# A change to a kernel

A Trainium2 kernel in raw Bass. Each change is traced through the code before it is run; then its result is given, and at the end why.

## The inputs

From the reference program:

~~~python
kernel_name = 'mk_perceiver_d2_seqx_r8_4ee678'
~~~

The reference program's inputs, by name, type and shape:

~~~text
x: float32 [2, 128, 128]
ctx_1024: float32 [2, 2048, 128]
L0_xattn_Wq: float32 [128, 128]
L0_xattn_bq: float32 [128]
L0_xattn_Wk: float32 [128, 128]
L0_xattn_bk: float32 [128]
L0_xattn_Wv: float32 [128, 128]
L0_xattn_bv: float32 [128]
L0_xattn_Wo: float32 [128, 128]
L0_xattn_bo: float32 [128]
L0_attn_Wq: float32 [128, 128]
L0_attn_Wk: float32 [128, 128]
L0_attn_Wv: float32 [128, 128]
L0_attn_Wb: float32 [16, 128]
L0_attn_bb: float32 [16]
L0_attn_Wo: float32 [128, 128]
L0_attn_bo: float32 [128]
L0_attn_scale: float32 [128]
L0_ffn_signatures_raw: float32 [64, 128]
L0_ffn_knot_values: float32 [8]
L0_ffn_temperature: float32 [1]
L0_ffn_compress_w1: float32 [128, 32]
L0_ffn_compress_b1: float32 [32]
L0_ffn_compress_w2: float32 [32, 2]
L0_ffn_compress_b2: float32 [2]
L0_ffn_spline_w1: float32 [64, 2, 16]
L0_ffn_spline_b1: float32 [64, 16]
L0_ffn_spline_w2: float32 [64, 16, 1]
L0_ffn_spline_b2: float32 [64, 1]
L0_ffn_directions: float32 [64, 128]
L0_ffn_norm_gamma: float32 [128]
L0_ffn_norm_beta: float32 [128]
L0_ffn_output_scale: float32 [1]
L1_xattn_Wq: float32 [128, 128]
L1_xattn_Wkv: float32 [128, 256]
L1_attn_Wq: float32 [1024, 128]
L1_attn_Wk: float32 [1024, 128]
L1_attn_Wv: float32 [1024, 128]
L1_attn_Wa: float32 [1024, 128]
L1_attn_ba: float32 [1024]
L1_attn_Wb: float32 [16, 128]
L1_attn_bb: float32 [16]
L1_attn_Wg: float32 [1024, 128]
L1_attn_Wo: float32 [128, 1024]
L1_attn_qcw: float32 [1024, 1, 4]
L1_attn_qcb: float32 [1024]
L1_attn_kcw: float32 [1024, 1, 4]
L1_attn_kcb: float32 [1024]
L1_attn_vcw: float32 [1024, 1, 4]
L1_attn_vcb: float32 [1024]
L1_attn_ln_w: float32 [64]
L1_attn_ln_b: float32 [64]
L1_ffn_Wg: float32 [128, 8]
L1_ffn_We: float32 [8, 128, 128]
L1_ffn_be: float32 [8, 128]
~~~

## The kernel

This version passes the check below. Parts that the changes do not touch are left out, as marked.

~~~python
from contextlib import ExitStack
import concourse.bass as bass
from concourse import mybir
ALU = mybir.AluOpType
ACT = mybir.ActivationFunctionType
F32 = mybir.dt.float32
BF16 = mybir.dt.bfloat16
I32 = mybir.dt.int32
AX_X = mybir.AxisListType.X
ARENA2 = 15680
P = 128
B = 2
SK = 2048
H = 16
NG = 8
KT = SK // P
PARTS_Q = (1, 2, 1, 2, 3, 1)
PARTS_K = (1, 1, 2, 2, 1, 3)
# ... lines 19 to 33 left out
WA1S, WA1S_N = columns(("b", P), ("qcw", 32), ("qcb", 8), ("kcw", 32), ("kcb", 8), ("vcw", 32), ("vcb", 8),
                       ("lnw", 8), ("lnb", 8), ("ba", 8), ("bb", 1))
WF1, WF1_N = columns(("g", 8), ("e", 1024), ("be", P))
def perceiver_kernel(nc, ins, out):
    with ExitStack() as ctx:
        def sb(name, shape, dt=F32):
            return ctx.enter_context(nc.sbuf_tensor(name, shape, dt))
        def sem(name):
            return ctx.enter_context(nc.semaphore(name))
        cst = sb("cst", [P, C_N])
        ident = cst[:, C["ident"]]
        X = sb("X", [P, B, P])
        XN = sb("XN", [P, B, P])
        XT = sb("XT", [P, B * P])
# ... lines 48 to 53 left out
        wa1s = sb("wa1s", [P, WA1S_N])
# ... lines 55 to 57 left out
        banks = ctx.enter_context(nc.psum_tensor("banks", [P, 8, 512], F32))
        arena = sb("arena", [P, 16384])
        arena2 = sb("arena2", [P, ARENA2])
        Kst = arena[:, :].bitcast(BF16).rearrange("p (pair k) -> p pair k", pair=8)
# ... lines 62 to 65 left out
            return arena2[:, at[0] - n:at[0]]
        V0 = take(B * KT * 144 + 32)
        Kpart = {n: take(B * SK // 2).bitcast(BF16) for n in (1, 2, 3)}
        Kres = take(1024).rearrange("p (n k) -> p n k", n=2)
# ... lines 70 to 75 stand in the diff
        mrow = sb("mrow", [P, NG, 4, 2], BF16)
        OT = sb("OT", [P, 2, P])
        att = sb("att", [P, B, P])
# ... lines 79 to 89 stand in the diff
        rot = take(512).rearrange("p (b g d) -> p b g d", b=B, d=8)
        rot2 = take(512).rearrange("p (b g d) -> p b g d", b=B, d=8)
        va = take(B * H * 9).rearrange("p (b h e) -> p b h e", b=B, h=H)
        gate = take(96)
        decay = take(2 * P).rearrange("p (n t) -> p n t", n=2)
# ... lines 95 to 98 left out
        s.update({n: sem(n) for n in ("a0_proj", "a0_min", "a0_exp", "a0_z", "a0_ez", "a0_beta", "a0_betaT", "a0_cum",
# ... lines 100 to 117 left out
        s.update({n: sem(n) for n in ("f0_sig", "f0_knots", "f0_ones", "f0_scores", "f0_exp", "f0_h", "f0_gelu", "f0_comp",
# ... lines 119 to 125 left out
        s.update({n: sem(n) for n in ("in_ctx", "x1_wqk", "x1_wqk_in", "x1_q", "x1_q_in", "x1_scores", "x1_max",
                                      "x1_probs", "x1_turned", "x1_turned_act", "x1_turned_dve", "x1_u", "x1_u_in",
                                      "x1_out")})
        CH = 16
        NC = P // CH
        EARLY = 13
        tri = lambda r: r * (r - 1) // 2
        wa1 = arena[:, 12288:16384]
        wgo = PT[:, :, :].rearrange("p n k -> p (n k)")
        kq = ctxT[:, :].rearrange("p (blk c b n t) -> p blk c b n t", blk=8, c=NC, b=B, n=2)
# ... lines 136 to 143 left out
        vb = take(2048).rearrange("p (b t i) -> p b t i", b=B, t=P)
        a1 = take(2048).rearrange("p (b t i) -> p b t i", b=B, t=P)
        pre = take(2 * NC * 17 * 8).rearrange("p (b c r i) -> p b c r i", b=B, c=NC, r=17)
        O1 = take(2048).rearrange("p (b t i) -> p b t i", b=B, t=P)
        D1all = take(3 * B * 136 * 8)
        D1 = [D1all[:, 2176 * n:2176 * (n + 1)].rearrange("p (b n i) -> p b n i", b=B, i=8)
              for n in (1, 2, 0)]
        nb = take(256).rearrange("p (b t) -> p b t", b=B)
# ... lines 152 to 163 left out
        Ap = early[:, 2304:2496].bitcast(BF16).rearrange("p (i part n) -> p part n i", i=8, part=3)
        Ares = Qf[:, 0, 0:128].rearrange("p (n i) -> p n i", i=8)
        AEt = early[0:48, 1280:1792].bitcast(BF16)
        Gp = arena[:, 12288:15360].bitcast(BF16).rearrange("p (x nt part h) -> p x nt part h", x=4, nt=32, part=3)
# ... lines 168 to 185 stand in the diff
                                      "a1_gq", "a1_kn", "a1_kn_in", "a1_gx", "a1_pre", "a1_ae", "a1_ae_in", "a1_abc",
                                      "a1_dk", "a1_wk", "a1_u", "a1_ou", "a1_o", "a1_xd", "a1_xdT", "a1_dut_act",
                                      "a1_dut_dve", "a1_ds", "a1_s", "a1_sadd", "a1_sk", "a1_skn_act", "a1_skT",
                                      "a1_skT_read")})
# ... lines 190 to 197 left out
        s.update({n: sem(n) for n in ("f1_psum", "f1_shift", "f1_exp", "f1_gates", "f1_gatesT_in")})
        class Count:
            def __init__(self, eng, name):
                self.eng, self.sem, self.n = eng, s[name], 0
            def link(self, ins):
                self.mark(ins)
                self.settle()
            def mark(self, ins):
                self.n += 1
                ins.then_inc(self.sem, 1)
            def settle(self):
                self.eng.wait_ge(self.sem, self.n)
        @block.sync
        def _(sp):
            sp.dma_start(X[:, :, :], ins["x"].rearrange("p (b d) -> p b d", b=B)).then_inc(s["in_x"], 16)
            sp.dma_start(cst[:, :], ins["const"]).then_inc(s["in_const"], 16)
            sp.dma_start(wx0[:, :], ins["w_x0"]).then_inc(s["in_wx0"], 16)
            for i in range(4):
                sp.dma_start(ctxT[:, 1024 * i:1024 * (i + 1)], ins["ctxT"][:, 1024 * i:1024 * (i + 1)]
# ... lines 217 to 239 stand in the diff
            sp.dma_start(ctxN.rearrange("p t d -> p (t d)"), ins["ctx"]).then_inc(s["in_ctx"], 16)
            sp.dma_start(wa1, ins["w_a1"][:, 0:4096]).then_inc(s["in_wa1"], 16)
            sp.dma_start(wgo, ins["w_a1"][:, 4096:6144]).then_inc(s["in_wa1"], 16)
            sp.wait_ge(s["out_done"], 1)
            sp.dma_start(out.rearrange("b t d -> t b d"), X[:, :, :]).then_inc(s["stored"], 16)
            sp.wait_ge(s["stored"], 16)
        @block.gpsimd
        def _(pool):
            pool.memset(V0[:, B * KT * 144:], 1.0)
            pool.memset(V0[:, 0:B * KT * 144].rearrange("p (n e) -> p n e", e=9)[:, :, 8:9], 1.0).then_inc(s["vones_done"], 1)
            for c in range(8):
                pool.wait_ge(s["k2_done"], c + 1)
                pool.tensor_tensor(Kpart[3][:, 512 * c:512 * (c + 1)], Kres[:, c % 2, :],
                                   Kpart[2][:, 512 * c:512 * (c + 1)], ALU.subtract).then_inc(s["k3_done"], 1)
            psteps = Count(pool, "pool_steps")
            plink = psteps.link
# ... lines 256 to 265 left out
            for j in range(2, 8):
                plink(pool.tensor_tensor(total, total, tiles[:, :, j], ALU.add))
            plink(pool.tensor_scalar(up[:, 0:8], total, 0.0, None, ALU.is_gt))
            plink(pool.tensor_scalar(up[:, 8:16], total, 0.0, None, ALU.is_lt))
            pool.tensor_tensor(sig[:, 0:8], up[:, 0:8], up[:, 8:16], ALU.subtract).then_inc(s["f0_sig"], 1)
            pool.wait_ge(s["f0_sig"], 1)
            plink(pool.tensor_tensor(dknot[:, 0:7], wf0[:, WF0["knots"]][:, 1:8], wf0[:, WF0["knots"]][:, 0:7],
# ... lines 273 to 299 stand in the diff
            for r in range(CH):
                i = pool.tensor_tensor(prec[:, :, r + 1, :], prec[:, :, r, :], a1c[:, :, r, :], ALU.mult)
                if r < CH - 1:
                    plink(i)
            i.then_inc(s["a1_pre"], 1)
            pool.wait_ge(s["a1_pre"], 1)
            whole = prec[:, :, CH, :]
            plink(pool.tensor_copy(Ap[:, 0], whole))
            plink(pool.tensor_tensor(Ares, whole, Ap[:, 0], ALU.subtract))
            plink(pool.tensor_copy(Ap[:, 1], Ares))
            plink(pool.tensor_tensor(Ap[:, 2], Ares, Ap[:, 1], ALU.subtract))
# ... lines 311 to 335 stand in the diff
                i = weigh_q(0, r)
            plink(i)
            for c in range(NC):
                rows = lambda r: D1[c % 3][:, :, tri(r + 1):tri(r + 1) + r + 1, :]
                pool.wait_ge(s["a1_u"], c + 1)
                if c < NC - 1:
# ... lines 342 to 356 left out
                for r in range(1, CH + 1):
                    last = None
                    if c + 2 < NC and r >= 2:
                        last = decay(c + 2, r)
                        if r == CH:
                            last.then_inc(s["a1_dk"], 1)
# ... lines 363 to 368 left out
                if c + 2 < NC:
                    pool.wait_ge(s["a1_dk"], c + 3)
# ... lines 371 to 373 left out
        def _(pe):
            pe.wait_ge(s["in_const"], 16)
            pe.wait_ge(s["in_wx0"], 16)
            def transpose_xn(n):
                pe.wait_ge(s["xn_ready"], n + 1)
                for b in range(B):
                    ins_ = pe.transpose(banks[:, 7, P * b:P * (b + 1)], XN[:, b, :], ident)
                ins_.then_inc(s["xT_psum"], 1)
                pe.wait_ge(s["xT_ready"], n + 1)
            transpose_xn(0)
            pe.matmul(banks[:, 6, 0:256], wx0[:, WX0["q"]], XT[:, :], start=True, stop=True).then_inc(s["q_psum"], 1)
            for c in range(8):
                pe.wait_ge(in_ctxT[c // 2], 16)
                if c >= 2:
                    pe.wait_ge(s["k1_done"], c - 1)
                    pe.wait_ge(s["kres_done"], c - 1)
                pe.matmul(banks[:, c % 2, :], wx0[:, WX0["k"]], ctxT[:, 512 * c:512 * (c + 1)], start=True, stop=True
                          ).then_inc(s["k_psum"], 1)
# ... lines 392 to 398 left out
                m.then_inc(s["v_psum"], 1)
            def max_score(n):
                g, r = divmod(n, 16)
                b, hg = divmod(g, 4)
# ... lines 403 to 409 stand in the diff
                              Kst[0:STACK, h // 2, SK * b + 512 * c:SK * b + 512 * (c + 1)], start=True, stop=True)
                if n % 2:
                    m.then_inc(s["max_scores"], 1)
            def turn_max(g):
# ... lines 414 to 420 left out
            def score(n):
                g, k = divmod(n, KT)
                b, hg = divmod(g, 4)
# ... lines 424 to 427 left out
                for i in range(2):
                    pair = 2 * hg + i
# ... lines 430 to 433 left out
            def weigh(n):
                g, k = divmod(n, KT)
                b, hg = divmod(g, 4)
# ... lines 437 to 444 left out
            def turn_out(g):
                pe.wait_ge(s["o_copied"], g + 1)
                pe.wait_ge(s["mrow_in"], min(g + 2, NG))
# ... lines 448 to 453 left out
            pe.wait_ge(s["q_parts"], 1)
# ... lines 455 to 472 left out
            def turn_att(n):
                if n == 0:
                    pe.wait_ge(s["o_normed"], NG)
# ... lines 476 to 493 left out
            pe.transpose(banks[:, 6, P:P + 32], decay[0:32, 1, :], ident[0:32, 0:32]).then_inc(s["a0_cumT"], 1)
# ... lines 495 to 501 left out
            for c in range(8):
                b, hg = divmod(c, 4)
# ... lines 504 to 509 left out
            for c in range(8):
                b, hg = divmod(c, 4)
# ... lines 512 to 525 left out
            pe.matmul(banks[0:32, 2, 0:256], wf0[:, WF0["cw1"]], XT[:, :], start=True, stop=True).then_inc(s["f0_h"], 1)
# ... lines 527 to 546 left out
            pe.matmul(banks[:, 6, 0:256], wqk[:, :], XT[:, :], start=True, stop=True).then_inc(s["x1_q"], 1)
# ... lines 548 to 570 left out
                m = pe.matmul(banks[:, 4 * b + 1, 0:P], u1T[:, P * b:P * (b + 1)], wx1[:, WX1["v"]], start=True, stop=True)
                m.then_inc(s["x1_out"], 1)
            transpose_xn(4)
            pe.wait_ge(s["in_wa1"], 32)
# ... lines 575 to 639 stand in the diff
                            for hp in range(2):
                                i = pe.matmul(banks[64 * hp:64 * hp + 64, 4 + b, 64 * blk:64 * blk + 64],
                                              kN[rows, P * blk + 64 * hp:P * blk + 64 * hp + 64],
                                              DUt[rows, 512 * hp + 64 * blk:512 * hp + 64 * blk + 64],
                                              start=True, stop=True)
                    i.then_inc(s["a1_ds"], 1)
                    for b in range(B):
                        for hp in range(2):
                            n = 8 * (NC * b + c)
                            i = pe.matmul(banks[64 * hp:64 * hp + 64, 2 + b, :],
                                          lanes[:, n:n + 1].to_broadcast([48, 64]),
# ... lines 651 to 659 stand in the diff
                                         kq[:, blk, c, :, :, :].rearrange("p b n t -> p (b n t)"), ident)
                    i.then_inc(s["a1_kn"], 1)
                pe.wait_ge(s["a1_kn_in"], 3 * c + 2)
                for blk in range(8):
                    for hp in range(2):
                        for b in range(B):
                            pair = [kq[64 * hp:64 * hp + 64, blk, c + n, b, :, :].rearrange("p n t -> p (n t)")
                                    for n in range(2)]
# ... lines 668 to 673 stand in the diff
                        for hp in range(2):
                            for b in range(B):
                                q4 = 64 * hp + 32 * b
                                pe.matmul(banks[q4:q4 + 32, 0, 64 * blk:64 * blk + 64],
                                          kq[64 * hp:64 * hp + 64, blk, c + 1, b, :, :].rearrange("p n t -> p (n t)"),
                                          S1d[64 * hp:64 * hp + 64, b, 64 * blk:64 * blk + 64],
# ... lines 680 to 701 left out
                for i8 in range(8):
                    for hp in range(2):
                        half = slice(64 * hp, 64 * hp + 64)
# ... lines 705 to 708 left out
            pe.wait_ge(s["a1_o"], NC)
# ... lines 710 to 743 left out
        def _(act):
            def copy_xT(n):
                act.wait_ge(s["xT_psum"], n + 1)
                act.activation(XT[:, :], banks[:, 7, 0:256], ACT.Copy).then_inc(s["xT_ready"], 1)
            copy_xT(0)
            act.wait_ge(s["in_wx0"], 16)
            for c in range(8):
                act.wait_ge(s["k_psum"], c + 1)
                act.activation(Kpart[1][:, 512 * c:512 * (c + 1)], banks[:, c % 2, :], ACT.Identity,
                               bias=wx0[:, WX0["bk"]]).then_inc(s["k1_done"], 1)
            def copy_out(g):
# ... lines 755 to 757 left out
                act.activation(OT[:, g % 2, :], banks[:, 6, 0:P], ACT.Copy).then_inc(s["o_copied"], 1)
# ... lines 759 to 774 left out
            act.activation(gate[:, 32:64], gate[:, 0:32], ACT.Exp, scale=-1.0).then_inc(s["a0_ez"], 1)
# ... lines 776 to 784 left out
            act.activation(gates[:, :, :], banks[:, 0:2, 0:72], ACT.Exp, scale=dknot[:, 7:8]).then_inc(s["f0_exp"], 1)
# ... lines 786 to 794 left out
            act.activation(wqk[:, :], banks[:, 6, 0:P], ACT.Copy).then_inc(s["x1_wqk_in"], 1)
            copy_xT(3)
            act.wait_ge(s["x1_q"], 1)
            act.activation(q1T[:, :], banks[:, 6, 0:256], ACT.Copy, scale=float(P) ** -0.5).then_inc(s["x1_q_in"], 1)
# ... lines 799 to 803 left out
            for b in range(B):
                for c in (0, 2):
                    act.wait_ge(s["x1_turned"], 4 * b + c + 1)
                    act.activation(probs1T[:, b, 4 * c:4 * c + 4, :].rearrange("p t q -> p (t q)"),
                                   banks[:, 4 * b + c, :], ACT.Copy).then_inc(s["x1_turned_act"], 1)
            for b in range(B):
                act.wait_ge(s["x1_u"], b + 1)
                act.activation(u1T[:, P * b:P * (b + 1)], banks[:, 4 * b, 0:P], ACT.Copy).then_inc(s["x1_u_in"], 1)
            copy_xT(4)
            def sigmoid(m):
                act.wait_ge(s["a1_conv"], m + 1)
                if m >= 4:
# ... lines 816 to 823 stand in the diff
                elif name == "g":
                    if i >= 2:
                        act.wait_ge(s["a1_gate"], i - 1)
                        act.wait_ge(s["a1_gateb"], i - 1)
                    act.activation(gsig[:, i % 2, :], src, ACT.Sigmoid).then_inc(s["a1_lin"], 1)
# ... lines 829 to 834 stand in the diff
                        act.wait_ge(s["a1_silu"], m - 7)
                    act.activation(conv[m % 8], src, ACT.Identity, scale=wa1s[:, WA1S[name + "cw"]][:, 4 * i + 3:4 * i + 4],
                                   bias=wa1s[:, WA1S[name + "cb"]][:, i:i + 1]).then_inc(s["a1_lin"], 1)
# ... lines 838 to 842 left out
            for x in range(4):
                b, hp = divmod(x, 2)
                act.wait_ge(s["a1_gram"], b + 1)
                act.activation(Gp[:, 2 * b:2 * b + 2, :, 0, 8 * hp:8 * hp + 8],
                               banks[:, x, :].rearrange("p (c h nt) -> p c nt h", c=2, h=8), ACT.Copy
                               ).then_inc(s["a1_g1"], 1)
# ... lines 849 to 868 stand in the diff
                    act.activation(kN[:, 512 * half:512 * (half + 1)], banks[0:64, 7, :], ACT.Copy
                                   ).then_inc(s["a1_kn_in"], 1)
                act.wait_ge(s["a1_gx"], c + 1)
# ... lines 872 to 877 stand in the diff
                act.wait_ge(s["a1_sk"], c + 1)
                act.activation(SKn[:, :], banks[:, 0, :], ACT.Copy, scale=cst[:, C["q_scale"]]).then_inc(s["a1_skn_act"], 1)
            act.wait_ge(s["a1_cent"], 1)
            act.activation(Osq, O1, ACT.Square).then_inc(s["a1_sq"], 1)
# ... lines 882 to 885 left out
            act.activation(gatesT, banks[0:8, 5, 0:256], ACT.Copy).then_inc(s["f1_gatesT_in"], 1)
        @block.vector
        def _(dve):
# ... lines 889 to 917 left out
            dve.wait_ge(s["q_psum"], 1)
# ... lines 919 to 926 left out
                    i = dve.tensor_scalar(Qm[part][:, hh, :], P0, cst[:, C["half"]][:, hh:hh + 1], None, ALU.mult)
# ... lines 928 to 930 left out
            i.then_inc(s["q_parts"], 1)
            for c in range(8):
                cols = slice(512 * c, 512 * (c + 1))
                dve.wait_ge(s["k1_done"], c + 1)
                if c >= 2:
                    dve.wait_ge(s["k3_done"], c - 1)
                dve.scalar_tensor_tensor(Kres[:, c % 2, :], banks[:, c % 2, :], wx0[:, WX0["bk"]], Kpart[1][:, cols],
                                         ALU.add, ALU.subtract).then_inc(s["kres_done"], 1)
                dve.wait_ge(s["kres_done"], c + 1)
                dve.tensor_copy(Kpart[2][:, cols], Kres[:, c % 2, :]).then_inc(s["k2_done"], 1)
# ... lines 941 to 958 left out
            def place_max(g):
                b, hg = divmod(g, 4)
# ... lines 961 to 964 left out
            def normalise(g):
                b, hg = divmod(g, 4)
# ... lines 967 to 969 left out
                dve.tensor_tensor(att[:, b, 32 * hg:32 * (hg + 1)].rearrange("p (j e) -> p j e", j=4), o[:, :, 0:8],
                                  small[:, 36:40, None].to_broadcast([P, 4, 8]), ALU.mult).then_inc(s["o_normed"], 1)
# ... lines 972 to 986 left out
            dve.tensor_tensor(X[:, :, :].rearrange("p b d -> p (b d)"), X[:, :, :].rearrange("p b d -> p (b d)"),
                              work[:, 0:256], ALU.add).then_inc(s["x_ready"], 1)
            dve.wait_ge(s["x_ready"], 1)
# ... lines 990 to 992 left out
            dve.tensor_tensor(gate[:, 0:32].rearrange("p (b h) -> p b h", b=B), banks[:, 0:2, 384:400],
                              wa0[:, WA0["bb"]][:, None, :].to_broadcast([P, B, H]), ALU.add).then_inc(s["a0_z"], 1)
# ... lines 995 to 1032 left out
            for c in range(8):
                b, hg = divmod(c, 4)
# ... lines 1035 to 1047 left out
            pair = lambda a: a[:, None, :].to_broadcast([P, B, a.shape[1]])
# ... lines 1049 to 1059 left out
                i = dve.scalar_tensor_tensor(h2[:, b, :], hx[:, b, :], small[:, 44 + b:45 + b], wa0[:, WA0["scale"]],
                                             ALU.mult, ALU.mult)
# ... lines 1062 to 1077 left out
            for k in range(7):
                dst = gflat if k == 0 else seg[:, k, :]
# ... lines 1080 to 1151 left out
            for n, (name, i8) in enumerate(plan):
                if name == "b":
                    nbf = nb[:, :, :].rearrange("p b t -> p (b t)")
                    dve.wait_ge(s["a1_lin"], 1)
                    dve.tensor_scalar(nbf, nbf, -1.0 / 64, None, ALU.mult).then_inc(s["a1_beta"], 1)
                elif name == "g":
                    dve.wait_ge(s["a1_lin"], n + 1)
                    dve.tensor_scalar(gatew[:, :, :, i8], gsig[:, i8 % 2, :].rearrange("p (b t) -> p b t", b=B),
                                      wa1s[:, WA1S["lnw"]][:, i8:i8 + 1], None, ALU.mult).then_inc(s["a1_gate"], 1)
                elif n in convs[1::2]:
                    dve.wait_ge(s["a1_lin"], n + 1)
                    for k in (1, 2, 3):
# ... lines 1164 to 1184 stand in the diff
                if x >= 2:
                    dve.wait_ge(s["a1_g2"], x - 1)
                b, hp = divmod(x, 2)
                part = [Gp[:, 2 * b:2 * b + 2, :, n, 8 * hp:8 * hp + 8] for n in range(3)]
                dve.tensor_tensor(Gres[:, x % 2], banks[:, x, :].rearrange("p (c h nt) -> p c nt h", c=2, h=8),
                                  part[0], ALU.subtract).then_inc(s["a1_gres"], 1)
# ... lines 1191 to 1206 stand in the diff
                return dve.tensor_tensor(WK[:, :, r, 1:r + 1, :], D1[c % 3][:, :, tri(r):tri(r) + r, :],
                                         GK[:, :, c, r, 0:r, None].to_broadcast([P, B, r, 8]), ALU.mult)
            def sum_output(c, r):
                return dve.tensor_reduce(O1[:, :, CH * c + r, :],
                                         D1[c % 3][:, :, tri(r + 1):tri(r + 1) + r + 1, :].rearrange("p b s i -> p b i s"),
                                         AX_X, ALU.add)
            dve.wait_ge(s["a1_dk"], 1)
# ... lines 1214 to 1217 left out
            dve.wait_ge(s["a1_pre"], 2)
            link(dve.tensor_copy(WK[:, :, :, 0, :], vb[:, :, 0:CH, :]))
            sk = banks[:, 6, :].rearrange("p (i b n t) -> p n b t i", i=8, b=B, n=2)
            for c in range(NC):
# ... lines 1222 to 1267 left out
                if c < NC - 1:
                    dve.wait_ge(s["a1_dk"], c + 2)
# ... lines 1270 to 1286 left out
            dve.wait_ge(s["a1_ou"], 2 * NC)
# ... lines 1288 to 1290 left out
            dve.tensor_tensor(O1[:, :, t, :], O1[:, :, t, :], T1[(NC - 1) % 2], ALU.add).then_inc(s["a1_o"], 1)
            dve.wait_ge(s["a1_o"], NC)
            dve.wait_ge(s["a1_osum"], 1)
            lanes_of = lambda v: v.rearrange("p (b t) -> p b t", b=B)[:, :, :, None].to_broadcast([P, B, P, 8])
# ... lines 1295 to 1304 stand in the diff
            link(dve.tensor_tensor(Xf, Xf, banks[:, 2, 0:256], ALU.add))
            layer_norm(X, XN, s["xn_ready"])
            over8 = lambda v: v[:, :, None].to_broadcast([P, B, 8])
            dve.wait_ge(s["f1_psum"], 1)
# ... lines 1309 to 1340 left out
def _layout(inp):
# ... lines 1342 to 1356 left out
    half = ((t[:, None] // 8) % 2 == np.arange(2)[None, :]).astype(f)
    lanes = (t[:, None] % 16 == t[None, :] // 8).astype(f)
# ... lines 1359 to 1411 left out
~~~

## The check

Each version is built for the chip and then run in the instruction-level simulator with its race detector on. The run must end, and the outputs must be finite and agree with the reference within bounds. A version can fail by a data race, a semaphore race, a deadlock, NaN or inf, wrong values, a read of memory that it has not written, or a refusal by the build. The simulator fills memory that was never written with NaN and refuses most reads of bytes that still belong to an earlier tile. The race detector takes semaphore waits and drains, with what follows from them, as order. Queue order serves between TensorE's matmuls and transposes, except in the row-tile case below; on another engine it does not order a compute instruction's write after an earlier compute instruction's read, whatever the distance. It also counts as data races, when nothing orders them, two engines on one PSUM bank and 32-partition quadrant, reads included; two matmuls from different row tiles of one tiling mode into one bank and quadrant; and two Pool instructions in which different Q7 cores both read or both write the same 16 partitions, the cores being counted from each operand's start partition. A wait on an engine's compute instruction covers its earlier compute instructions. Most reads of SBUF or PSUM bytes last written under another tensor's name are refused, padding included.

## Change 1, to the kernel above

~~~diff
--- before.py
+++ after.py
@@ -70,6 +70,8 @@
         PT = sb("PT", [P, 4, 512])
         Qst = sb("Qst", [P, 8, 2, B, P], BF16)
         Qm = {n: work[:, 256 * (n - 1):256 * n].bitcast(BF16).rearrange("p (hh q) -> p hh q", hh=2) for n in (1, 2, 3)}
+        q_dram = nc.dram_tensor("q_parts_dram", (3, P, 512), BF16).ap()
+        k_dram = nc.dram_tensor("k_parts_dram", (3, P, B * SK), BF16).ap()
         Qf = sb("Qf", [P, 3, B * P])
         identb = sb("identb", [P, P], BF16)
         mx = sb("mx", [P, NG, 8])
@@ -79,11 +81,11 @@
         attT = sb("attT", [P, B, P])
         s = {n: sem(n) for n in (
             "in_x", "in_const", "in_wx0", "in_ones", "in_late", "in_wa1", "dve_steps", "pool_steps",
-            "xn_ready", "xT_psum", "xT_ready", "q_psum", "q_parts", "k_psum", "k1_done", "kres_done",
+            "xn_ready", "xT_psum", "xT_ready", "q_psum", "q_parts", "q_out", "k_out", "k_psum", "k1_done", "kres_done",
             "k2_done", "k3_done", "v_psum", "v_done", "vones_done", "max_scores", "max_read", "mrow_ready", "mrow_psum",
             "mrow_in", "scores", "probs", "pv", "o_copied", "oT_psum", "o_normed", "att_ready", "attT_psum",
             "attT_ready", "y_psum", "x_ready", "out_done", "stored")}
-        kst_in = [sem(f"kst_in{g}") for g in range(NG)]
+        kst_in = [sem(f"kst_in{n}") for n in range(5)]
         in_ctxT = [sem(f"in_ctxT{i}") for i in range(4)]
         block = ctx.enter_context(nc.Block())
         at[0] = 0
@@ -168,18 +170,26 @@
         Gres = arena[:, 15360:16384].rearrange("p (m c nt h) -> p m c nt h", m=2, c=2, h=8)
         Gh = arena2[0:48, GH0:GH0 + 4096].bitcast(BF16).rearrange("p (g n) -> p g n", g=16)
         lanes = sb("lanes", [48, P], BF16)
-        plan = [("b", 0)]
+        units = [[("b", 0)]]
         for i in range(8):
-            plan += [("k", i), ("q", i), ("a", i)]
+            units += [[("k", i), ("q", i)], [("g", i), ("a", i)]]
         for i in range(0, 8, 2):
-            plan += [("v", i), ("v", i + 1), ("g", i), ("g", i + 1)]
+            units += [[("v", i), ("v", i + 1)]]
+        plan = [item for unit in units for item in unit]
+        place = [(u, k) for u, unit in enumerate(units) for k in range(len(unit))]
         convs = [n for n, (name, i) in enumerate(plan) if name in "kqv"]
-        gate_at = [n for n, (name, i) in enumerate(plan) if name == "g"]
+        place_last = [n if k == len(units[u]) - 1 else n + 1 for n, (u, k) in enumerate(place)]
+        def product(n):
+            u, k = place[n]
+            return banks[:, (4, 5, 7)[u % 3], 256 * k:256 * (k + 1)]
         conv = [D1all[:, 256 * i:256 * (i + 1)] for i in range(8)]
         csig = D1all[:, 2048:3072].rearrange("p (n t) -> p n t", n=4)
         gsig = D1all[:, 3072:3584].rearrange("p (n t) -> p n t", n=2)
         gatew = arena[:, 2048:4096].rearrange("p (b t i) -> p b t i", b=B, t=P)
         gateb = D1all[:, 3584:4096].rearrange("p (n t) -> p n t", n=2)
+        def turned_gram(g):
+            return banks[:, :, :].bitcast(BF16)[0:48, (4, 5, 0, 1)[g % 4], :].rearrange(
+                "p (t m n s) -> p n t m s", t=8, m=4, n=2)[:, 0]
         s.update({n: sem(n) for n in ("a1_psum", "a1_lin", "a1_conv", "a1_sig", "a1_silu",
                                       "a1_beta", "a1_gate", "a1_gateb", "a1_gateb_used", "a1_osum", "a1_cent", "a1_sq", "a1_og", "a1_y", "a1_a", "a1_gram", "a1_g1", "a1_gres", "a1_g2", "a1_g3", "a1_gt", "a1_gt_dve",
                                       "a1_gt_act", "a1_bc", "a1_gk",
@@ -217,23 +227,42 @@
                              ).then_inc(in_ctxT[i], 16)
             sp.dma_start(Kst[STACK:STACK + 2, :, :],
                          ins["ones"][:, None, :].to_broadcast([2, 8, 4096])).then_inc(s["in_ones"], 16)
+            def q_part(part):
+                return Qm[part].rearrange("p hh q -> p (hh q)")
+            def gather(dst, scratch, part, pairs, cols):
+                return sp.dma_start(dst, scratch[part - 1].rearrange("(pair s) n -> s pair n", s=16)[:, pairs, cols])
             sp.wait_ge(s["q_parts"], 1)
-            for g in range(NG):
-                b, hg = divmod(g, 4)
-                for pair in (2 * hg, 2 * hg + 1):
+            for part in (1, 2, 3):
+                sp.dma_start(q_dram[part - 1], q_part(part)).then_inc(s["q_out"], 16)
+            for pair in (0, 1):
+                for r, part in enumerate(PARTS_Q):
+                    sp.dma_start(Qst[16 * r:16 * r + 16, pair, :, :, :].rearrange("p hh b q -> p (hh b q)"),
+                                 q_part(part)[16 * pair:16 * pair + 16]).then_inc(kst_in[0], 16)
+            sp.wait_ge(s["k2_done"], 4)
+            sp.wait_ge(s["k3_done"], 4)
+            sp.wait_ge(s["k1_done"], 4)
+            for pair in (0, 1):
+                for r, part in enumerate(PARTS_K):
+                    sp.dma_start(Kst[16 * r:16 * r + 16, pair, 0:SK], Kpart[part][16 * pair:16 * pair + 16, 0:SK]
+                                 ).then_inc(kst_in[0], 16)
+            for b in range(B):
+                keys = slice(SK * b, SK * (b + 1))
+                if b == 1:
+                    sp.wait_ge(s["k2_done"], 8)
+                    sp.wait_ge(s["k3_done"], 8)
+                    sp.wait_ge(s["k1_done"], 8)
+                for part in (1, 2, 3):
+                    sp.dma_start(k_dram[part - 1][:, keys], Kpart[part][:, keys]).then_inc(s["k_out"], 16)
+                if b == 0:
+                    sp.wait_ge(s["q_out"], 16 * 3)
                     for r, part in enumerate(PARTS_Q):
-                        if b == 0:
-                            sp.dma_start(Qst[16 * r:16 * r + 16, pair, :, :, :].rearrange("p hh b q -> p (hh b q)"),
-                                         Qm[part][16 * pair:16 * pair + 16].rearrange("p hh q -> p (hh q)")
-                                         ).then_inc(kst_in[g], 16)
-                if hg == 0:
-                    sp.wait_ge(s["k2_done"], 4 * (b + 1))
-                    sp.wait_ge(s["k3_done"], 4 * (b + 1))
-                    sp.wait_ge(s["k1_done"], 4 * (b + 1))
-                for pair in (2 * hg, 2 * hg + 1):
+                        gather(Qst[16 * r:16 * r + 16, 2:8, :, :, :].rearrange("p pair hh b q -> p pair (hh b q)"),
+                               q_dram, part, slice(2, 8), slice(0, 512)).then_inc(kst_in[1], 16)
+                sp.wait_ge(s["k_out"], 16 * 3 * (b + 1))
+                for first, last, n in ((2, 4, 1), (4, 8, 2)) if b == 0 else ((0, 4, 3), (4, 8, 4)):
                     for r, part in enumerate(PARTS_K):
-                        sp.dma_start(Kst[16 * r:16 * r + 16, pair, SK * b:SK * (b + 1)],
-                                     Kpart[part][16 * pair:16 * pair + 16, SK * b:SK * (b + 1)]).then_inc(kst_in[g], 16)
+                        gather(Kst[16 * r:16 * r + 16, first:last, keys], k_dram, part, slice(first, last), keys
+                               ).then_inc(kst_in[n], 16)
             for tile, name in ((wa0, "w_a0"), (wf0, "w_f0"), (wx1, "w_x1"), (wa1s, "w_a1s"), (wf1, "w_f1")):
                 sp.dma_start(tile[:, :], ins[name]).then_inc(s["in_late"], 16)
             sp.wait_ge(s["pv"], NG * KT)
@@ -273,27 +302,39 @@
                                      ALU.subtract))
             pool.memset(hT[32:33, :], 1.0).then_inc(s["f0_knots"], 1)
             pool.wait_ge(s["f0_knots"], 1)
-            for n, (name, i8) in enumerate(plan):
-                if name in "kqv":
-                    m = convs.index(n)
-                    pool.wait_ge(s["a1_sig"], m + 1)
-                    y = conv[m % 8].rearrange("p (b c t) -> p c b t", b=B, c=NC)
-                    sig_ = csig[:, m % 4, :].rearrange("p (b c t) -> p c b t", b=B, c=NC)
-                    if name == "v":
-                        dst = vb[:, :, :, i8].rearrange("p b (c t) -> p c b t", c=NC)
-                    else:
-                        dst = kq[:, i8, :, :, "kq".index(name), :]
-                    pool.tensor_tensor(dst, y, sig_, ALU.mult).then_inc(s["a1_silu"], 1)
-                if name == "g":
-                    pool.wait_ge(s["a1_lin"], n + 1)
-                    if i8 >= 2:
-                        pool.wait_ge(s["a1_gateb_used"], i8 - 1)
-                    pool.tensor_scalar(gateb[:, i8 % 2, :], gsig[:, i8 % 2, :], wa1s[:, WA1S["lnb"]][:, i8:i8 + 1],
-                                       None, ALU.mult).then_inc(s["a1_gateb"], 1)
+            for m, n in enumerate(convs):
+                name, i8 = plan[n]
+                pool.wait_ge(s["a1_sig"], m + 1)
+                y = conv[m % 8].rearrange("p (b c t) -> p c b t", b=B, c=NC)
+                sig_ = csig[:, m % 4, :].rearrange("p (b c t) -> p c b t", b=B, c=NC)
+                if name == "v":
+                    dst = vb[:, :, :, i8].rearrange("p b (c t) -> p c b t", c=NC)
+                else:
+                    dst = kq[:, i8, :, :, "kq".index(name), :]
+                pool.tensor_tensor(dst, y, sig_, ALU.mult).then_inc(s["a1_silu"], 1)
             pool.wait_ge(s["a1_gateb"], 8)
             pool.wait_ge(s["a1_silu"], 24)
             pool.wait_ge(s["a1_gate"], 8)
             pool.wait_ge(s["a1_gateb_used"], 8)
+            def decay(c, r):
+                D = D1[c % 3]
+                return pool.tensor_tensor(D[:, :, tri(r):tri(r) + r - 1, :], D[:, :, tri(r - 1):tri(r - 1) + r - 1, :],
+                                          a1[:, :, CH * c + r - 1, None, :].to_broadcast([P, B, r - 1, 8]), ALU.mult)
+            def decays(c):
+                for r in range(1, CH + 1):
+                    i = pool.memset(D1[c % 3][:, :, tri(r) + r - 1, :], 1.0)
+                plink(i)
+                for r in range(2, CH + 1):
+                    i = decay(c, r)
+                    if r < CH:
+                        plink(i)
+                i.then_inc(s["a1_dk"], 1)
+                pool.wait_ge(s["a1_dk"], c + 1)
+            decays(0)
+            pool.wait_ge(s["a1_beta"], 1)
+            for b in range(B):
+                i = pool.tensor_tensor(vb[:, b], vb[:, b], nb[:, b, :, None].to_broadcast([P, P, 8]), ALU.mult)
+            plink(i)
             plink(pool.memset(pre[:, :, :, 0, :], 1.0))
             a1c = a1.rearrange("p b (c r) i -> p (b c) r i", r=CH)
             prec = pre.rearrange("p b c r i -> p (b c) r i")
@@ -311,25 +352,13 @@
             for par in range(2):
                 plink(pool.memset(E1[par][:, :, 0, :], 1.0))
                 plink(pool.memset(XD[par][:, :, :, :], 0.0))
-            def decay(c, r):
-                D = D1[c % 3]
-                return pool.tensor_tensor(D[:, :, tri(r):tri(r) + r - 1, :], D[:, :, tri(r - 1):tri(r - 1) + r - 1, :],
-                                          a1[:, :, CH * c + r - 1, None, :].to_broadcast([P, B, r - 1, 8]), ALU.mult)
             def weigh_q(c, r):
                 rows = slice(tri(r + 1), tri(r + 1) + r + 1)
                 return pool.tensor_tensor(D1[c % 3][:, :, rows, :], D1[c % 3][:, :, rows, :],
                                           GQ[:, :, c, r, 0:r + 1, None].to_broadcast([P, B, r + 1, 8]), ALU.mult)
-            for c in range(2):
-                for r in range(1, CH + 1):
-                    plink(pool.memset(D1[c][:, :, tri(r) + r - 1, :], 1.0))
-                for r in range(2, CH + 1):
-                    i = decay(c, r)
-                    if r < CH:
-                        plink(i)
-                i.then_inc(s["a1_dk"], 1)
-                pool.wait_ge(s["a1_dk"], c + 1)
             pool.memset(XD[0][:, :, :, CH:CH + 1], 0.0).then_inc(s["a1_pre"], 1)
             pool.wait_ge(s["a1_pre"], 2)
+            decays(1)
             pool.wait_ge(s["a1_gq"], 8)
             pool.wait_ge(s["a1_wk"], 1)
             for r in range(CH - 1):
@@ -403,7 +432,8 @@
                 j, c = divmod(r, 4)
                 half, h = n // 2, 4 * hg + j
                 if r == 0:
-                    pe.wait_ge(kst_in[g], 16 * (24 if b == 0 else 12))
+                    which, count = ((0, 24), (1, 12), (2, 6), (2, 6), (3, 6), (3, 6), (4, 6), (4, 6))[g]
+                    pe.wait_ge(kst_in[which], 16 * count)
                 if n % 2 == 0 and half >= 2:
                     pe.wait_ge(s["max_read"], half - 1)
                 m = pe.matmul(banks[:, 2 * (half % 2) + n % 2, :], Qst[0:STACK, h // 2, h % 2, b, :],
@@ -575,65 +605,80 @@
             def add_gateb(k):
                 pe.wait_ge(s["a1_gateb"], k + 1)
                 for b in range(B):
-                    m = pe.matmul(banks[:, 6 + b, 0:P], gateb[:, k % 2, P * b:P * (b + 1)],
-                                  wgo[:, 1024 + P * k:1024 + P * (k + 1)], start=(k == 0), stop=(k == 7))
+                    m = pe.matmul(banks[:, 6, P * b:P * (b + 1)], gateb[:, k % 2, P * b:P * (b + 1)],
+                                  wgo[:, 1024 + P * k:1024 + P * (k + 1)], start=(k == 0 and b == 0),
+                                  stop=(k == 7 and b == 1))
                 m.then_inc(s["a1_gateb_used"], 1)
-            for n, (name, i) in enumerate(plan):
-                if n >= 6:
-                    pe.wait_ge(s["a1_lin"], n - 5)
-                    if plan[n - 6][0] in "kqv":
-                        pe.wait_ge(s["a1_conv"], convs.index(n - 6) + 1)
-                w = wa1s[:, WA1S["b"]] if name == "b" else wgo[:, P * i:P * (i + 1)] if name == "g" else \
-                    wa1[:, 1024 * "qkva".index(name) + P * i:1024 * "qkva".index(name) + P * (i + 1)]
-                pe.matmul(banks[:, n % 6, 0:256], w, XT[:, :], start=True, stop=True).then_inc(s["a1_psum"], 1)
-                if name == "g" and i >= 2:
-                    add_gateb(i - 2)
-            add_gateb(6)
-            add_gateb(7)
-            pe.wait_ge(s["a1_silu"], 24)
-            for b in range(B):
-                for c4 in range(2):
-                    for blk in range(8):
+            def gram(blk):
+                pe.wait_ge(s["a1_silu"], 2 * blk + 2)
+                for b in range(B):
+                    for c4 in range(2):
                         for hp in range(2):
                             for m in range(4):
                                 kqc = kq[64 * hp:64 * hp + 64, blk, 4 * c4 + m, b, :, :].rearrange("p n t -> p (n t)")
-                                i = pe.matmul(banks[32 * m:32 * m + 32, 2 * b + hp, 32 * (8 * c4 + blk):32 * (8 * c4 + blk) + 32],
+                                i = pe.matmul(banks[32 * m:32 * m + 32, 2 * b + hp,
+                                                    32 * (8 * c4 + blk):32 * (8 * c4 + blk) + 32],
                                               kqc, kqc, start=True, stop=True)
-                i.then_inc(s["a1_gram"], 1)
+                    if blk == 7:
+                        i.then_inc(s["a1_gram"], 1)
+            n = 0
+            for u, unit in enumerate(units):
+                if u >= 3:
+                    done = sum(len(x) for x in units[:u - 2])
+                    pe.wait_ge(s["a1_lin"], done)
+                    if units[u - 3][0][0] in "kv":
+                        pe.wait_ge(s["a1_conv"], sum(name in "kqv" for name, _ in plan[:done]))
+                for name, i in unit:
+                    w = wa1s[:, WA1S["b"]] if name == "b" else wgo[:, P * i:P * (i + 1)] if name == "g" else \
+                        wa1[:, 1024 * "qkva".index(name) + P * i:1024 * "qkva".index(name) + P * (i + 1)]
+                    pe.matmul(product(n), w, XT[:, :], start=True, stop=True).then_inc(s["a1_psum"], 1)
+                    n += 1
+                name, i = unit[0]
+                if name == "k" and i >= 2:
+                    gram(i - 2)
+                if name == "g" and i >= 1:
+                    add_gateb(i - 1)
+                if name == "v" and i == 0:
+                    add_gateb(7)
+                    gram(6)
+                if name == "v" and i == 4:
+                    gram(7)
             half_banks = banks[:, :, :].bitcast(BF16)
+            read = ("a1_gt_dve", "a1_gt_act")
+            placed = ("a1_gk", "a1_gq")
             def turn_gram(g):
                 b, c4, half, n2 = g // 8, g // 4 % 2, g // 2 % 2, g % 2
                 pe.wait_ge(s["a1_g2"], 2 * b + 2)
                 pe.wait_ge(s["a1_g3"], 2 * b + 2)
-                if g >= 2:
-                    pe.wait_ge(s[("a1_gt_dve", "a1_gt_act")[n2]], g // 2)
+                if g >= 4:
+                    pe.wait_ge(s[read[n2]], g // 2 - 1)
                 for t in range(8):
-                    i = pe.transpose(half_banks[0:48, 4 + n2, P * t:P * (t + 1)],
+                    i = pe.transpose(half_banks[0:48, (4, 5, 0, 1)[g % 4], P * t:P * (t + 1)],
                                      Gp[:, 2 * b + c4, CH * n2 + 8 * half + t, :, :].rearrange("p part h -> p (part h)"),
                                      identb[:, :])
                 i.then_inc(s["a1_gt"], 1)
             def spread_gram(g):
-                pe.wait_ge(s[("a1_gt_dve", "a1_gt_act")[g % 2]], g // 2 + 1)
-                if g >= 2:
-                    pe.wait_ge(s[("a1_gk", "a1_gq")[g % 2]], g // 2)
-                pe.matmul(banks[:, 6 + g % 2, :], lanes[:, :], Gh[:, g, :], start=True, stop=True
+                pe.wait_ge(s[read[g % 2]], g // 2 + 1)
+                if g == 0:
+                    pe.wait_ge(s["x_ready"], 2)
+                if g == 2:
+                    pe.wait_ge(s["a1_g3"], 4)
+                if g >= 4:
+                    pe.wait_ge(s[placed[g % 2]], g // 2 - 1)
+                pe.matmul(banks[:, (6, 7, 2, 3)[g % 4], :], lanes[:, :], Gh[:, g, :], start=True, stop=True
                           ).then_inc(s["a1_bc"], 1)
+            for g in range(2):
+                turn_gram(g)
             for g in range(16):
-                turn_gram(g)
-                if g >= 1:
-                    spread_gram(g - 1)
-            spread_gram(15)
-            pe.wait_ge(s["a1_pre"], 2)
-            for i8 in range(8):
-                i = pe.transpose(half_banks[0:48, 4, P * i8:P * (i8 + 1)],
-                                 Ap.rearrange("p part n i -> p i part n")[:, i8].rearrange("p part n -> p (part n)"),
-                                 identb[:, :])
-            i.then_inc(s["a1_ae"], 1)
-            pe.wait_ge(s["a1_ae_in"], 1)
+                if g + 2 < 16:
+                    turn_gram(g + 2)
+                spread_gram(g)
             pe.wait_ge(s["a1_gk"], 8)
             pe.wait_ge(s["a1_gq"], 8)
             for c in range(NC - 1):
                 if c >= 1:
+                    if c == 1:
+                        pe.wait_ge(s["a1_ae_in"], 1)
                     for b in range(B):
                         rows = slice(32 * b, 32 * b + 32)
                         for blk in range(8):
@@ -651,9 +696,7 @@
                                           AEt[:, 512 * hp:512 * (hp + 1)], start=True, stop=True)
                     i.then_inc(s["a1_abc"], 1)
                 for half in range(2):
-                    if c + half == 0:
-                        pe.wait_ge(s["x_ready"], 2)
-                    else:
+                    if c + half > 0:
                         pe.wait_ge(s["a1_kn_in"], 3 * c + half)
                     for blk in range(4 * half, 4 * half + 4):
                         i = pe.transpose(banks[0:64, 7, P * (blk % 4):P * (blk % 4 + 1)],
@@ -668,6 +711,13 @@
                             i = pe.matmul(banks[32 * b:32 * b + 32, 1 + 6 * hp, 32 * blk:32 * blk + 32], pair[0], pair[1],
                                           start=True, stop=True)
                 i.then_inc(s["a1_gx"], 1)
+                if c == 0:
+                    pe.wait_ge(s["a1_pre"], 2)
+                    for i8 in range(8):
+                        i = pe.transpose(half_banks[0:48, 4, P * i8:P * (i8 + 1)],
+                                         Ap.rearrange("p part n i -> p i part n")[:, i8].rearrange("p part n -> p (part n)"),
+                                         identb[:, :])
+                    i.then_inc(s["a1_ae"], 1)
                 if c >= 1:
                     pe.wait_ge(s["a1_s"], c)
                     for blk in range(8):
@@ -816,8 +866,8 @@
                     act.wait_ge(s["a1_silu"], m - 3)
                 act.activation(csig[:, m % 4, :], conv[m % 8], ACT.Sigmoid).then_inc(s["a1_sig"], 1)
             for n, (name, i) in enumerate(plan):
-                act.wait_ge(s["a1_psum"], n + 1)
-                src = banks[:, n % 6, 0:256]
+                act.wait_ge(s["a1_psum"], place_last[n] + 1)
+                src = product(n)
                 if name == "b":
                     act.activation(nb[:, :, :].rearrange("p b t -> p (b t)"), src, ACT.Sigmoid,
                                    bias=wa1s[:, WA1S["bb"]]).then_inc(s["a1_lin"], 1)
@@ -829,6 +879,11 @@
                 elif name == "a":
                     act.activation(a1[:, :, :, i], src.rearrange("p (b t) -> p b t", b=B), ACT.Sigmoid,
                                    bias=wa1s[:, WA1S["ba"]][:, i:i + 1]).then_inc(s["a1_lin"], 1)
+                    act.wait_ge(s["a1_lin"], n)
+                    if i >= 2:
+                        act.wait_ge(s["a1_gateb_used"], i - 1)
+                    act.activation(gateb[:, i % 2, :], gsig[:, i % 2, :], ACT.Copy, scale=wa1s[:, WA1S["lnb"]][:, i:i + 1]
+                                   ).then_inc(s["a1_gateb"], 1)
                 else:
                     m = convs.index(n)
                     if m >= 8:
@@ -849,20 +904,19 @@
                 act.wait_ge(s["a1_gres"], x + 1)
                 act.activation(Gp[:, 2 * b:2 * b + 2, :, 1, 8 * hp:8 * hp + 8], Gres[:, x % 2], ACT.Copy
                                ).then_inc(s["a1_g2"], 1)
+            def copy_gram(g):
+                act.wait_ge(s["a1_gt"], g + 1)
+                act.activation(Gh[:, g, :].rearrange("p (t m s) -> p t m s", t=8, m=4),
+                               turned_gram(g), ACT.Copy).then_inc(s["a1_gt_act"], 1)
+            copy_gram(1)
             for g in range(1, 16, 2):
                 b, c4, half = g // 8, g // 4 % 2, g // 2 % 2
-                act.wait_ge(s["a1_gt"], g + 1)
-                act.activation(Gh[:, g, :].rearrange("p (t m s) -> p t m s", t=8, m=4),
-                               banks[:, :, :].bitcast(BF16)[0:48, 5, :].rearrange("p (t m n s) -> p n t m s", t=8, m=4, n=2)[:, 0],
-                               ACT.Copy).then_inc(s["a1_gt_act"], 1)
+                if g + 2 < 16:
+                    copy_gram(g + 2)
                 act.wait_ge(s["a1_bc"], g + 1)
                 act.activation(GQ[:, b, 4 * c4:4 * c4 + 4, 8 * half:8 * half + 8, :].rearrange("p m t s -> p t m s"),
-                               banks[:, 7, :].rearrange("p (t m s) -> p t m s", t=8, m=4), ACT.Copy, scale=0.125
-                               ).then_inc(s["a1_gq"], 1)
-            act.wait_ge(s["a1_ae"], 1)
-            act.activation(AEt[:, :].rearrange("p (l i) -> p i l", i=8),
-                           banks[:, :, :].bitcast(BF16)[0:48, 4, :].rearrange("p (i l) -> p i l", i=8), ACT.Copy
-                           ).then_inc(s["a1_ae_in"], 1)
+                               banks[:, (6, 7, 2, 3)[g % 4], :].rearrange("p (t m s) -> p t m s", t=8, m=4), ACT.Copy,
+                               scale=0.125).then_inc(s["a1_gq"], 1)
             for c in range(NC - 1):
                 for half in range(2):
                     act.wait_ge(s["a1_kn"], 2 * c + half + 1)
@@ -872,6 +926,11 @@
                 for hp in range(2):
                     i = act.activation(arena[0:64, 1024 + 256 * hp:1280 + 256 * hp], banks[0:64, 1 + 6 * hp, 0:256], ACT.Copy)
                 i.then_inc(s["a1_kn_in"], 1)
+                if c == 0:
+                    act.wait_ge(s["a1_ae"], 1)
+                    act.activation(AEt[:, :].rearrange("p (l i) -> p i l", i=8),
+                                   banks[:, :, :].bitcast(BF16)[0:48, 4, :].rearrange("p (i l) -> p i l", i=8), ACT.Copy
+                                   ).then_inc(s["a1_ae_in"], 1)
                 act.wait_ge(s["a1_xdT"], 2 * c + 1)
                 act.activation(DUt[0:64, :].rearrange("p (l i) -> p i l", i=8)[:, 0:4, :],
                                banks[0:64, 2, :].rearrange("p (i l) -> p i l", i=4), ACT.Copy).then_inc(s["a1_dut_act"], 1)
@@ -1164,21 +1223,16 @@
                         for x in (n - 1, n):
                             cw, c8 = wa1s[:, WA1S[plan[x][0] + "cw"]], plan[x][1]
                             y = conv[convs.index(x) % 8].rearrange("p (b t) -> p b t", b=B)
-                            z = banks[:, x % 6, 0:256].rearrange("p (b t) -> p b t", b=B)
+                            z = product(x).rearrange("p (b t) -> p b t", b=B)
                             i = dve.scalar_tensor_tensor(y[:, :, k:P], z[:, :, 0:P - k], cw[:, 4 * c8 + 3 - k:4 * c8 + 4 - k],
                                                          y[:, :, k:P], ALU.mult, ALU.add)
                             if k == 3:
                                 i.then_inc(s["a1_conv"], 1)
                         if k < 3:
                             link(i)
-            dve.wait_ge(s["a1_silu"], 24)
             dve.wait_ge(s["a1_beta"], 1)
-            for b in range(B):
-                i = dve.scalar_tensor_tensor(vb[:, b], vb[:, b], -64.0, nb[:, b, :, None].to_broadcast([P, P, 8]),
-                                             ALU.mult, ALU.mult)
-            link(i)
             dve.wait_ge(s["a1_gateb_used"], 8)
-            dve.tensor_tensor(X[:, :, :], X[:, :, :], banks[:, 6:8, 0:P], ALU.add).then_inc(s["x_ready"], 1)
+            dve.tensor_tensor(X[:, :, :], X[:, :, :], banks[:, 6, 0:256].rearrange("p (b d) -> p b d", b=B), ALU.add).then_inc(s["x_ready"], 1)
             dve.tensor_copy(lanes[:, :], cst[0:48, C["lanes"]])
             for x in range(4):
                 dve.wait_ge(s["a1_g1"], x + 1)
@@ -1191,16 +1245,19 @@
                 dve.wait_ge(s["a1_gres"], x + 1)
                 dve.wait_ge(s["a1_g2"], x + 1)
                 dve.tensor_tensor(part[2], Gres[:, x % 2], part[1], ALU.subtract).then_inc(s["a1_g3"], 1)
+            def copy_gram(g):
+                dve.wait_ge(s["a1_gt"], g + 1)
+                dve.tensor_copy(Gh[:, g, :].rearrange("p (t m s) -> p t m s", t=8, m=4),
+                                turned_gram(g)).then_inc(s["a1_gt_dve"], 1)
+            copy_gram(0)
             for g in range(0, 16, 2):
                 b, c4, half = g // 8, g // 4 % 2, g // 2 % 2
-                dve.wait_ge(s["a1_gt"], g + 1)
-                dve.tensor_copy(Gh[:, g, :].rearrange("p (t m s) -> p t m s", t=8, m=4),
-                                banks[:, :, :].bitcast(BF16)[0:48, 4, :].rearrange("p (t m n s) -> p n t m s", t=8, m=4, n=2)[:, 0]
-                                ).then_inc(s["a1_gt_dve"], 1)
+                if g + 2 < 16:
+                    copy_gram(g + 2)
                 dve.wait_ge(s["a1_bc"], g + 1)
                 w = nb[:, b, 64 * c4:64 * (c4 + 1)].rearrange("p (m r) -> p r m", m=4)[:, 8 * half:8 * half + 8, :, None]
                 dve.tensor_tensor(GK[:, b, 4 * c4:4 * c4 + 4, 8 * half:8 * half + 8, :].rearrange("p m t s -> p t m s"),
-                                  banks[:, 6, :].rearrange("p (t m s) -> p t m s", t=8, m=4),
+                                  banks[:, (6, 7, 2, 3)[g % 4], :].rearrange("p (t m s) -> p t m s", t=8, m=4),
                                   w.to_broadcast([P, 8, 4, CH]), ALU.mult).then_inc(s["a1_gk"], 1)
             dve.wait_ge(s["a1_gk"], 8)
             def weights_k(c, r):
@@ -1295,10 +1352,12 @@
             dve.tensor_tensor(O1, O1, lanes_of(banks[:, 0, 0:256]), ALU.subtract).then_inc(s["a1_cent"], 1)
             dve.wait_ge(s["a1_osum"], 2)
             v, y, t1, t2 = (work[:, 256 * n:256 * (n + 1)] for n in range(4))
-            link(dve.tensor_scalar(v, banks[:, 1, 0:256], 1e-5, None, ALU.add))
+            link(dve.tensor_scalar(v, banks[:, 1, 0:256], 1e-5 / 4096, None, ALU.add))
             inv_sqrt(v, y, t1, t2)
             dve.wait_ge(s["a1_sq"], 1)
-            link(dve.tensor_tensor(O1, O1, lanes_of(y), ALU.mult))
+            for b in range(B):
+                i = dve.scalar_tensor_tensor(O1[:, b], O1[:, b], -1.0, lanes_of(y)[:, b], ALU.mult, ALU.mult)
+            link(i)
             dve.tensor_tensor(O1, O1, gatew, ALU.mult).then_inc(s["a1_og"], 1)
             dve.wait_ge(s["a1_y"], 1)
             Xf = X[:, :, :].rearrange("p b d -> p (b d)")
~~~

### Trace

1. Hunks in order.
 - DRAM scratch `q_dram`, `k_dram`.
 - Semaphores `q_out`, `k_out`; `kst_in` goes from 8 to 5.
 - `plan` regrouped into `units`; products in banks 4, 5, 7 by halves; `turned_gram` over banks 4, 5, 0, 1.
 - SP: direct copies for pairs 0-1, gathers through DRAM for the rest.
 - Pool: only silu in its loop, gateb removed; `decays(0)` early, `vb *= nb` added, `decays(1)` after `a1_pre`.
 - PE `max_score`: new counts.
 - PE: `add_gateb` in bank 6 alone, `gram(blk)` interleaved, gram turn and spread over four banks each, `a1_ae` moved into c == 0.
 - ACT: gateb, new indices, AEt copy moved.
 - DVE: `product(x)`, the `a1_silu` 24 wait and vb scaling removed, X add from bank 6, new gram copies.
 - DVE end: eps / 4096 and factor -1.

2. Stack loads. `kst_in[0]`: 2·6 Q + 2·6 K = 24. `kst_in[1]`: 6 Q gathers + 6 K gathers = 12. `kst_in[2..4]`: 6 each. The tuple waits (0,24),(1,12),(2,6),(2,6),(3,6),(3,6),(4,6),(4,6), matching pairs 2·hg and 2·hg+1. Each wait is for a full total. `q_out` 48 and `k_out` 48 then 96 are waited before the gathers, and the second three K stores are issued only after the first 48 was met. The Trainium skill's DMA page asks for exactly this completion wait between dependent DMAs. The "(pair s) n -> s pair n" view, s=16, gives row 16·pair+s, as the direct copy does. Closed.

3. Product banks. Plan: b=0, k_i=1+4i, q_i=2+4i, g_i=3+4i, a_i=4+4i, v_i=33+i; 41 items, 21 units. ACT waits `place_last[n] + 1`, so both halves of a bank are written before it reads. Unit 3 (bank 4) waits `a1_lin` 1. Unit 4 (bank 5) waits lin 3 and conv 2. Unit 20 (v6,v7, bank 7) waits for unit 17: lin 35, conv 18. DVE reads a bank after `a1_lin` n+1, when ACT is done with both halves. Closed.

4. Gateb. ACT waits its own `a1_lin` n (g_i done) and `a1_gateb_used` i-1, meaning `add_gateb(i-2)`, issued at unit g_{i-1}. No cycle. In bank 6 only k=0, b=0 has start; b=1 at k=0 meets cleared bits and overwrites, which the Trainium skill's PSUM page gives as an idiom. Closed.

5. `gram(blk)` waits `a1_silu` 2·blk+2. Banks are 2b+hp, so row tiles hp=0 and hp=1 use different banks; quadrants 32m differ by column tile. At unit k_i, gram(i-2) needs conv 2i-3 while up to 2i+1 is issued, so the sigmoids may lag by at most four; the call sites of `sigmoid` are left out. Gp and Gres lie over wa1, yet ACT writes Gp only after meeting `a1_psum` 41. Closed apart from the lag.

6. Turn and spread. Turn 2 and 3 take banks 0 and 1 after g2>=2 and g3>=2, so x=0,1 are read. Spread 0 waits x_ready 2, which follows all DVE conv reads, bank 7 included. Spread 2 in bank 2 waits g3>=4. Turn 4 waits gt_dve 1, turn 6 waits 2, turn 15 waits gt_act 6 (g=11 read). Spread 4 waits gk 1, spread 15 waits gq 6. Copies run one group ahead on DVE and ACT, and PE runs two turns ahead; no cycle. Closed for PSUM.

7. AEt. At c=0 bank 4 is free (`a1_gk` 8), `a1_pre` 2 comes from Pool without needing ACT, and c == 1 waits `a1_ae_in` before banks 4+b are written. Closed.

8. Scaling. vb becomes -beta·v/64; the recurrence is linear in v, so O is scaled by -1/64 and its variance by 1/4096. Eps/4096 gives 64·rstd, and the factor -1 restores the sign. DVE's copy of vb into WK follows `a1_pre` 2, which covers Pool's multiplication. Closed.

9. Removed `dve.wait_ge(s["a1_silu"], 24)` and PE `pe.wait_ge(s["a1_silu"], 24)`. Did other accesses depend on them? `conv[m % 8]` is D1all[0:2048], read by Pool in `pool.tensor_tensor(dst, y, sig_, ALU.mult)`. Candidate overwriter: `Gh = arena2[0:48, GH0:GH0 + 4096]`. GH0's definition is left out, so its place must come from the printed sizes.

10. arena2 has 15680 columns. Printed takes: vb 2048, a1 2048, pre 2176, O1 2048, D1all 6528, nb 256: sum 15104, leaving at most 576. Gh's 4096 columns must overlap some of them. In the passing code Pool, after its four waits, wrote pre and both D1[0] (D1all 2176:4352) and D1[1] (4352:6528) with no wait on the gram copies, and vb, a1 and nb hold live data. What remains is O1 followed directly by D1all[0:2176], which is D1[2], first decayed only after `a1_gq` 8. The order `for n in (1, 2, 0)` fits that. The gap is 4224 columns, so GH0 is at O1's start or at most 128 beyond it, provided the unseen lines do not reset `at`.

11. Each Gh group is 256 fp32 columns. With GH0 at O1, groups 8..15 fall on conv[0..7]; groups 12..15 fall on conv[4..7], last used by m=20..23 (v4..v7). A shift of up to 128 still hits these slots.

12. Which order holds between Pool's silu of m=20..23 and the copies of groups 12..15? PE's `gram(7)` waits only silu 16. ACT's `sigmoid(23)` waits `a1_silu` m-3 = 20, covering m=0..19. ACT's conv 23 waits 16. The gate adds used to run through Pool but now come from ACT. `turn_gram` waits g2, g3 and the gt semaphores; `copy_gram` waits only `a1_gt`; none descends from silu 21..24. Pool alone waits `a1_silu` 24. So Pool's reads of conv[4..7] and the DVE/ACT writes `Gh[:, g, :]` on partitions 0..47 are unordered. Before the change, PE's wait for 24 ahead of the grams ordered them.

13. Does another Pool signal intervene? `a1_dk` and `a1_pre` are waited on DVE after the gram loop, and `a1_pre` on PE inside c == 0, both after group 15. The suspicion stands: in time Pool probably finishes first, but the detector takes only waits and drains, with what follows from them, as order here.

14. Weighing: transfers, banks, counts and scaling close. The lost silu wait is certain on every schedule if the derived Gh placement holds. The sigmoid lag is a weaker, unseen risk. The forecast is a data race on the conv slots under Gh.

Verdict before the run: it fails with a data race (chance of passing: 27 in 100).

### Result

The version failed with a data race.

~~~text
RaceCondition: Single-core race (core 0)
WRITE(arena2) without proper synchronization with prior op READ(arena2) which is Pool instruction #53, but this WRITE is only synchronized with Pool instructions through #52.
Prior Instruction I-241 :  PL TensorTensor wait:S[a1_sig]>=21 out=[dt.float32@arena2_set+4:[[15680, 128], [128, 8], [1024, 2], [8, 16]]] in=[dt.float32@arena2_set+9344:[[15680, 128], [16, 8], [128, 2], [1, 16]], dt.float32@arena2_set+10368:[[15680, 128], [16, 8], [128, 2], [1, 16]]] op=AluOpType.mult  update:S[a1_silu]++1
Current Instruction I-6102 : DVE TensorCopy wait:S[a1_gt]>=13 out=[dt.bfloat16@arena2_set+18688:[[31360, 48], [1, 512]]] in=[dt.bfloat16@banks_set+4096:[[8192, 48], [32, 32], [1, 16]]]  update:S[a1_gt_dve]++1
~~~

## Trying a fix

Step 12 found it: I-241 is Pool's silu of m=20 reading conv[4] at 9344, and I-6102 is DVE's copy of Gh group 12 (bf16 18688). PE's dropped `a1_silu` 24 wait, restored before the turns, orders both engines' copies through `a1_gt`.

~~~diff
--- before.py
+++ after.py
@@ -668,4 +668,5 @@
                 pe.matmul(banks[:, (6, 7, 2, 3)[g % 4], :], lanes[:, :], Gh[:, g, :], start=True, stop=True
                           ).then_inc(s["a1_bc"], 1)
+            pe.wait_ge(s["a1_silu"], 24)
             for g in range(2):
                 turn_gram(g)
~~~

All products and `gram(7)` are issued before the new wait, so silu 24 does not need anything behind it and no cycle arises. Every DVE and ACT copy of `Gh` then follows Pool's last read of `conv`, and through `a1_sig` the sigmoid reads too. The interleaved grams stay. Remaining risks are faults hidden behind this one: left-out placements of `early`, `GQ` or `WK`, the moved `AEt` copy, or the smaller variance in `inv_sqrt`. Chance of passing: 75 in 100.

The patched version passed the check.

The pass confirms that one wait on PE ahead of `turn_gram` orders both engines' copies, and that no second fault or deadlock shows; the patched version was not run on a chip. It cures the fault and keeps the interleaved grams. It gives up any overlap of the last silus with the turns of groups 0 to 11, which do not lie on `conv[4]` to `conv[7]`. Waits on DVE and ACT ahead of their `copy_gram` calls would also serve.

## Why change 1 failed

The deciding rule is the check's: a write needs a wait that covers the other engine's earlier read. Before the change DVE waited for the full silu count itself, and ACT inherited it through PE's wait ahead of the grams. The Trainium skill's architecture page calls unsynchronised concurrent access a real hazard. A chip has no such order either, so a late Pool could read `conv` values already overwritten by `Gh`; this was not run on a chip.

The trace in hindsight. Steps 9 to 12 decided it. Step 10 inferred GH0 from sizes because its definition is left out; the message confirms the placement at O1's start, 6272.

Step 7 is false in "`a1_pre` 2 comes from Pool without needing ACT": Pool first waits `a1_gateb` 8 and `a1_silu` 24, whose scaled gates (`gateb`) and sigmoids ACT supplies. Those ACT instructions come earlier on its queue, so there is still no cycle. Step 12's "gate adds" that "now come from ACT" are these `gateb` products; the adds into PSUM are PE's in both versions, and the finding does not rest on them.

Step 5 left the sigmoid lag open over unprinted calls. The patched version has the same grams and ended without deadlock, which settles it for the simulator.

To carry over. When a change removes a wait, list every buffer overlaid on what the awaited instructions read or write, and check that each access there is still ordered, directly or through other engines, after the last conflicting access to its own bytes. A smaller count serves only if it covers that access; here 20 did for `conv[0]` to `conv[3]` and not for `conv[4]` to `conv[7]`.
